# A change to a kernel

A Trainium2 kernel in raw Bass. Each change is traced through the code before it is run; then its result is given, and at the end why.

## The inputs

From the reference program:

~~~python
kernel_name = 'mk_flamingo_gated_d1_seqx_r4_0db451'
~~~

The reference program's inputs, by name, type and shape:

~~~text
x: float32 [4, 1024, 256]
ctx_1024: float32 [4, 77, 256]
itok_BxS_0_511: int32 [4, 1024]
g_xattn: float32 [1]
g_ffn: float32 [1]
L0_xattn_Wq: float32 [256, 256]
L0_xattn_Wkv: float32 [512, 256]
L0_xattn_Wo: float32 [256, 256]
L0_ffn_W_in: float32 [256, 1024]
L0_ffn_b_in: float32 [1024]
L0_ffn_W_out: float32 [1024, 256]
L0_ffn_b_out: float32 [256]
~~~

## The kernel

This version passes the check below. Parts that the changes do not touch are left out, as marked.

~~~python
from contextlib import ExitStack
import concourse.bass as bass
from concourse import mybir
P = 128
ALU = mybir.AluOpType
ACT = mybir.ActivationFunctionType
AX = mybir.AxisListType
F32 = mybir.dt.float32
F16 = mybir.dt.float16
BF16 = mybir.dt.bfloat16
I16 = mybir.dt.int16
I32 = mybir.dt.int32
LN_EPS = 1e-5
# ... lines 14 to 16 left out
NEG = -3.4028234663852886e38
POW2_BITS = 0x7F800000
HALF_TOP = 16384.0
def flamingo_kernel(nc, x, ctx_kv, seg, g_xattn, g_ffn, w_q, w_kv, w_o, w_in, b_in, w_out, b_out, out):
    NB, LQ, D = x.shape
    LKV = ctx_kv.shape[1]
    F = w_in.shape[1]
    H, HD = 16, D // 16
    KW = 4
    U = LKV + KW - 1
    C = D // P
    FC = F // P
    TB = LQ // P
    NT = NB * TB
    NP = NT // 2
# ... lines 32 to 34 left out
    with ExitStack() as ctx:
        def sem(name):
            return ctx.enter_context(nc.semaphore(name))
# ... lines 38 to 42 left out
            def put(self, name, shape, dt):
                n = size[dt]
                for d in shape[1:]:
                    n *= d
                off = (self.at + 31) // 32 * 32
                self.at = off + n
                assert self.at <= self.end, (name, self.at - self.end)
                return nc.alloc_sbuf_tensor_at(name, shape, dt, offset=off)
        HID = FC * GT * 4 * NG
        SLOT = HID // NG
        XN2T = C * NT * P * 4
        RES = NT * D * 4
        KEEP = 13824
# ... lines 56 to 59 left out
        keep_r = Region(base + HID, RES + KEEP)
# ... lines 61 to 64 left out
        xres = keep_r.put("xres", [P, NT, D], F32)
        win8 = keep_r.put("win8", [P, C, F], F16)
        wout8 = keep_r.put("wout8", [P, FC, D], F16)
        ident = keep_r.put("ident", [P, P], F32)
        ident16 = keep_r.put("ident16", [P, P], F16)
        neg = keep_r.put("neg", [P, NT, KW], F32)
        bout = keep_r.put("bout", [P, D], F32)
        bin_ = keep_r.put("bin_", [P, FC], F32)
        bin_ld = keep_r.put("bin_ld", [FC, P], F32)
        gates = keep_r.put("gates", [P, 2], F32)
        tanhs = keep_r.put("tanhs", [P, 2], F32)
        amax_win = keep_r.put("amax_win", [P, FC], F32)
        amax_wout = keep_r.put("amax_wout", [P, FC], F32)
        sc_win = keep_r.put("sc_win", [P, FC], F32)
        sc_wout = keep_r.put("sc_wout", [P, FC], F32)
        rel_wout = keep_r.put("rel_wout", [P, FC], F32)
        top_wout = keep_r.put("top_wout", [P, 3], F32)
        zscale = keep_r.put("zscale", [P, FC], F32)
        qx = keep_r.put("qx", [P, 8], F32)
        qh = keep_r.put("qh", [P, 8], F32)
        hmax = keep_r.put("hmax", [P, NG * FC // 2 + 1], F32)
# ... lines 86 to 92 stand in the diff
        wqT = a_r.put("wqT", [P, C, D], F32)
        woT = a_r.put("woT", [P, C, D], F32)
        def pair(name, shape, dt=F32):
            return [a_r.put(f"{name}{i}", shape, dt) for i in range(2)]
# ... lines 97 to 102 left out
        bn1 = a_r.put("bn1", [P, TB, 6], F32)
        mv1, ve1, rstd1 = a_r.put("mv1", [P, NT, 2], F32), a_r.put("ve1", [P, NT], F32), a_r.put("rstd1", [P, NT], F32)
        sum1, nmean1, ssq1 = a_r.put("sum1", [P, NT], F32), a_r.put("nmean1", [P, NT], F32), a_r.put("ssq1", [P, NT], F32)
        unread2 = a_r.put("unread2", [P, 4, D], BF16)
        sum2, nmean2, ssq2 = pair("sum2_", [P, 2]), pair("nmean2_", [P, 2]), pair("ssq2_", [P, 2])
        bn2 = pair("bn2_", [P, 2, 6])
        mv, ve, rstd, nbias = pair("mv", [P, 2, 2]), pair("ve", [P, 2]), pair("rstd", [P, 2]), pair("nbias", [P, 2])
        wq_sum, wq_mean = a_r.put("wq_sum", [P, C], F32), a_r.put("wq_mean", [P, C], F32)
        ctxT = a_r.put("ctxT", [P, C, NB * U], F32)
        wkvT = pre2_r.put("wkvT", [P, C, 2 * D], F32)
        seg_i = pre_r.put("seg_i", [U, NB * LQ], I32)
        late_r = Region(pre_r.at, TB * D * 2)
        unread = [late_r.put(f"unread{i}", [P, TB // 2, D], BF16) for i in range(2)]
        wkv_ld = pre_r.put("wkv_ld", [P, 2 * C, D], F32)
        ctx_ld = pre_r.put("ctx_ld", [U, NB, D], F32)
        seg_b = pre_r.put("seg_b", [U, NB * LQ], BF16)
# ... lines 119 to 124 left out
        seg_t = keep_r.put("seg_t", [P, NT], I32)
        seg_f = keep_r.put("seg_f", [P, NT], F32)
        jo = keep_r.put("jo", [U, KW], F32)
        kvp = keep_r.put("kvp", [U, 4, NB], F32)
# ... lines 129 to 138 left out
        bank45 = ctx.enter_context(nc.psum_tensor("bank45", [P, 1024], F32))
# ... lines 140 to 142 left out
        ps_t, ps_q = bank45[:, 0:512], bank45[:, 512:1024]
        ps_w, ps_y = bank67[:, 0:512], bank67[:, 512:1024]
        sc = [bank67[:, k * 2 * KW * H:(k + 1) * 2 * KW * H].rearrange("p (t o h) -> p t o h", t=2, o=KW) for k in range(2)]
        s_x = [sem(f"x_loaded{b}") for b in range(NB)]
        s_xa = sem("x_first_half_loaded")
        s_ctx, s_wkv, s_segb, s_segt = sem("ctx_loaded"), sem("wkv_loaded"), [sem(f"segb_loaded{b}") for b in range(NB)], sem("segt_loaded")
# ... lines 149 to 151 left out
        s_const = sem("consts_ready")
# ... lines 153 to 156 left out
        s_kv, s_kvscale, s_kvhi, s_kvlo = sem("kv_in_psum"), sem("kv_scales"), sem("kv_hi_ready"), sem("kv_lo_ready")
        s_oh, s_neg = sem("onehot_ready"), sem("neg_ready")
        s_winTp, s_winq, s_w8p, s_w8 = sem("winT_in_psum"), sem("win_quantised"), sem("win8_in_psum"), sem("win8_ready")
        s_wout8, s_rel = sem("wout8_ready"), sem("wout_row_ratio")
# ... lines 161 to 163 left out
        s_bn2 = sem("stats2_parts")
        s_sum1, s_nmean1, s_ssq1 = sem("x_sums"), sem("x_minus_means"), sem("x_square_sums")
        s_segc = sem("segments_clamped")
# ... lines 167 to 173 stand in the diff
        s_masked, s_smax, s_shift = sem("scores_masked"), sem("score_max"), sem("scores_shifted")
        s_exp, s_ssum, s_srec, s_p = sem("exp_ready"), sem("exp_sum"), sem("exp_sum_inv"), sem("probs_ready")
        s_vp, s_vc2 = sem("v_in_psum"), sem("v_copied")
        s_pv, s_pv2, s_o = sem("pv_products"), sem("pv_halves"), sem("o_tile_ready")
        s_oTp, s_oT, s_yp, s_x1 = sem("oT_in_psum"), sem("oT_ready"), sem("attn_out_in_psum"), sem("x1_ready")
        s_xn2, s_xn2Tp, s_xn2T = sem("xn2_ready"), sem("xn2T_in_psum"), sem("xn2T_ready")
        s_xmax = sem("xn2_max")
        s_pace = [sem("pace_vector"), sem("pace_scalar")]
        s_xall, s_qxr, s_qxs = sem("x_amax_diagonal"), sem("x_amax_in_psum"), sem("x_scale_ready")
# ... lines 183 to 192 left out
        s_base, s_out = sem("residual_stored"), sem("last_group_ready")
        s_stored = [sem("stored_even"), sem("stored_odd")]
        s_last = [sem("last_half0_stored"), sem("last_half1_stored")]
# ... lines 196 to 202 stand in the diff
            return min(u, ACT_FROM)
        ON_ACT = (3, FC - 1)
        BIN_AT = NB * U
# ... lines 206 to 211 left out
        def _(sp):
            sp.dma_start(ctx_ld[0:LKV, :, :], ctx_kv.rearrange("b j d -> j b d")).then_inc(s_ctx, 16)
            sp.dma_start(wkv_ld[:], w_kv.rearrange("(c p) d -> p c d", p=P)).then_inc(s_wkv, 16)
            sp.dma_start(xres[:, 0:TB // 2, :], x_d[0, :, 0:TB // 2, :]).then_inc(s_xa, 16)
            sp.dma_start(xres[:, TB // 2:TB, :], x_d[0, :, TB // 2:TB, :]).then_inc(s_x[0], 16)
            sp.dma_start(wo_ld[:], w_o.rearrange("(c p) d -> p c d", p=P)).then_inc(s_wo, 16)
            sp.dma_start(win_ld[:], w_in.rearrange("(c p) f -> p c f", p=P)).then_inc(s_win, 16)
            for b in range(1, NB):
                sp.dma_start(seg_i[:, b * LQ:(b + 1) * LQ], seg[b].partition_broadcast(U)).then_inc(s_segb[b], 16)
            for b in range(1, NB):
                sp.dma_start(xres[:, TB * b:TB * (b + 1), :], x_d[b]).then_inc(s_x[b], 16)
            sp.dma_start(wout_ld[:], w_out.rearrange("(c p) d -> p c d", p=P)).then_inc(s_wout, 16)
            for g in range(NG - 1):
                b, t0 = g * 4 // TB, g * 4 % TB
                sp.wait_ge(s_x1b, g + 1)
                sp.dma_start(out_d[b, :, t0:t0 + 4, :], xres[:, 4 * g:4 * g + 4, :]).then_inc(s_base, 16)
            sp.wait_ge(s_out, 1)
            sp.dma_start(out_d[NB - 1, :, TB - 4:TB - 2, :], y[(NG - 1) % 2][:, 0:2, :]).then_inc(s_last[0], 16)
# ... lines 230 to 234 left out
        def _(pool):
            pool.memset(ident[:], 0.0).then_inc(s_ident0, 1)
            pool.memset(ident16[:], 0.0).then_inc(s_ident0, 1)
# ... lines 238 to 244 stand in the diff
                                   pattern=[[-1, P]], channel_multiplier=1).then_inc(s_ident, 1)
            pool.iota(jo[:], pattern=[[1, KW]], base=0, channel_multiplier=1,
                      allow_small_or_imprecise_dtypes=True).then_inc(s_jo, 1)
            def inv_std1(n, at):
                if n < 2:
# ... lines 250 to 266 stand in the diff
                    pool.wait_ge(s_xn2, u - 1)
                pool.tensor_tensor(rstd[k][:], ve[k][:], consts[:, TB:TB + 2], ALU.pow).then_inc(s_rstd, 1)
            def weigh_v(u, k, t):
# ... lines 270 to 274 left out
                pool.tensor_tensor(v3, v3, pr[k][:, t].rearrange("p o h -> p (o h)").unsqueeze(2).broadcast_to([P, KW * H, HD]),
                                   ALU.mult).then_inc(s_pv, 1)
                pool.wait_ge(s_pv, n + 1)
                pool.tensor_tensor(v[:, 0:2, :], v[:, 0:2, :], v[:, 2:4, :], ALU.add).then_inc(s_pv2, 1)
                pool.wait_ge(s_pv2, n + 1)
# ... lines 280 to 285 stand in the diff
                if 2 <= i < NP + 1:
                    weigh_v(i - 2, k, 1)
                if 4 <= i < NP + 4:
                    inv_std2(i - 4, k)
# ... lines 290 to 298 stand in the diff
            for g in range(NG):
                v = xres[:, 4 * g:4 * g + 4, :]
                pool.wait_ge(s_xq, min(g + 3, NG + 1))
                pool.tensor_tensor(v, v, bout[:].unsqueeze(1).broadcast_to([P, 4, D]), ALU.add).then_inc(s_x1b, 1)
            pool.wait_ge(s_base, 16 * (NG - 1))
            for g in range(NG - 1):
                b, t0 = g * 4 // TB, g * 4 % TB
                pool.wait_ge(s_ys, 4 * g + 4)
                pool.dma_start(out_d[b, :, t0:t0 + 4, :], y[g % 2][:], accum_op=ALU.add).then_inc(s_stored[g % 2], 16)
        @block.scalar
        def _(act):
            act.dma_start(ctx_ld[LKV:U, :, :], ctx_kv[:, LKV - 1, :].partition_broadcast(U - LKV)).then_inc(s_ctx, 16)
            act.dma_start(bin_ld[:], b_in.rearrange("(c p) -> c p", p=P)).then_inc(s_small, 16)
            act.dma_start(wq_ld[:], w_q.rearrange("(c p) d -> p c d", p=P)).then_inc(s_wq, 16)
            act.dma_start(seg_i[:, 0:LQ], seg[0].partition_broadcast(U)).then_inc(s_segb[0], 16)
            act.dma_start(seg_t[:].rearrange("p (b t) -> p b t", b=NB), seg.rearrange("b (p t) -> p b t", p=P)).then_inc(s_segt, 16)
# ... lines 315 to 317 left out
            def copy(dst, src):
                return act.activation(dst, src, ACT.Copy)
# ... lines 320 to 323 left out
            copy(ctxT[:], bank67[:].rearrange("p (c n) -> p c n", c=C)[:, :, 0:NB * U]).then_inc(s_ctxT, 1)
# ... lines 325 to 328 left out
            for c in range(C):
                ins = act.activation(unread[0][:, c, :], wq_ld[:, c, :], ACT.Copy, accum_out=wq_sum[:, c:c + 1])
            ins.then_inc(s_wqs, 1)
            act.wait_ge(s_wqs, 1)
            act.activation(wq_mean[:], wq_sum[:], ACT.Copy, scale=-1.0 / D).then_inc(s_wqm, 1)
            act.wait_ge(s_wqm, 1)
            for c in range(C):
                ins = act.activation(wq_ld[:, c, :], wq_ld[:, c, :], ACT.Identity, bias=wq_mean[:, c:c + 1])
            ins.then_inc(s_wqc, 1)
# ... lines 338 to 341 left out
            def kv_high(b):
                act.wait_ge(s_kvscale, b + 1)
                t, c0 = kv_ap[b]
                act.activation(kvtab[:, b, 0, :], t[0:U, c0:c0 + 2 * D], ACT.Copy, scale=kvp[:, 2, b:b + 1]).then_inc(s_kvhi, 1)
            def round_win(hf):
                act.wait_ge(s_winsc, hf + 1)
                for f in range(hf * FC // 2, (hf + 1) * FC // 2):
                    at = f % (FC // 2) * D
                    ins = act.activation(w_i16[:, f, :], wide[hf][:, at:at + D], ACT.Copy, scale=sc_win[:, f:f + 1])
                ins.then_inc(s_winq, 1)
# ... lines 352 to 354 left out
            def norm2(u, k):
# ... lines 356 to 358 left out
                act.wait_ge(s_nb, u + 1)
                for t in range(2 if u < NP - 1 else 1):
                    ins = act.activation(xn2[k][:, t, :], xres[:, 2 * u + t, :], ACT.Identity,
                                         bias=nbias[k][:, t:t + 1], scale=rstd[k][:, t:t + 1])
                ins.then_inc(s_xn2, 1)
            def evac_oT(u, k):
                act.wait_ge(s_oTp, u + 1)
                if first(u, 2):
                    act.wait_ge(s_yp, u - 1)
                copy(oT[k][:].rearrange("p c n -> p (c n)"), ps_t).then_inc(s_oT, 1)
# ... lines 369 to 374 left out
            def exp(u, k):
                act.wait_ge(s_shift, u + 1)
                act.activation(sc[k], sc[k], ACT.Exp, scale=SCALE).then_inc(s_exp, 1)
            def evac_xn2T(u, k):
                act.wait_ge(s_xn2Tp, u + 1)
                hold(u)
                copy(xn2T[:, u // 2, :, k * 2 * P:(k + 1) * 2 * P], ps_t.rearrange("p (c n) -> p c n", c=C)).then_inc(s_xn2T, 1)
# ... lines 382 to 386 left out
            def evac_q(u, k):
# ... lines 388 to 390 left out
                b = u // (TB // 2)
                act.wait_ge(s_rstd1, b + 2 if b else u // (TB // 4) + 1)
                for t in range(2):
                    ins = act.activation(q[k][:, t, :], ps_q[:, t * D:(t + 1) * D], ACT.Copy,
                                         scale=rstd1[:, 2 * u + t:2 * u + t + 1])
                ins.then_inc(s_q, 1)
            def keep_win8(hf):
# ... lines 398 to 419 stand in the diff
                if n:
                    act.wait_ge(s_ssq2, n)
                for t in range(2):
                    ins = act.activation(unread2[:, t, :], xres[:, 2 * u + t, :], ACT.Copy, accum_out=sum2[k][:, t:t + 1])
                ins.then_inc(s_sum2, 1)
                act.wait_ge(s_sum2, n + 1)
                act.wait_ge(s_nb, u - 1)
                act.activation(nmean2[k][:], sum2[k][:], ACT.Copy, scale=-1.0 / D).then_inc(s_nmean2, 1)
            def squares2(u, k):
                n = u - ACT_FROM
                act.wait_ge(s_nmean2, n + 1)
                act.wait_ge(s_rstd, u - 1)
                for t in range(2):
# ... lines 433 to 445 stand in the diff
                    exp(i - 2, k)
                if on(0):
                    evac_xT(i, k)
                if on(1):
                    copy_v(i - 1, 0)
                if on(6):
                    evac_xn2T(i - 6, k)
                if on(0):
                    evac_q(i, k)
                if on(3):
                    evac_oT(i - 3, 1 - k)
                if on(5):
                    norm2(i - 5, 1 - k)
                if on(4) and on_act(i - 4):
# ... lines 460 to 500 stand in the diff
            round_win(1)
            keep_win8(1)
            act.wait_ge(s_qxs, 1)
            act.activation(qx[:, 6:7], consts[:, 0:1], ACT.Gelu)
            def gelu(g, k):
                for f in range(FC):
# ... lines 507 to 509 left out
                    act.activation(hidden[:, g, f, :], bank, ACT.Gelu, bias=bin_[:, f:f + 1],
                                   scale=zscale[:, f:f + 1]).then_inc(s_h, 1)
# ... lines 512 to 514 left out
            act.wait_ge(s_rel, 1)
            def round_h(g, k):
                for m in range(FC // 2):
# ... lines 518 to 522 left out
                    act.activation(hq[m][:, c0:2, :], hidden[:, g, 2 * m + c0:2 * m + 2, :], ACT.Copy,
                                   scale=qh[:, 3:4]).then_inc(s_hq, 1)
                    f = 2 * m + 1
                    if f in ON_ACT:
# ... lines 527 to 532 left out
                        act.activation(hhi[f][:], hq[m][:, 1, :], ACT.Copy,
                                       scale=rel_wout[:, f:f + 1]).then_inc(s_hhia, 1)
            def scale_out(g, k):
                if first(g, 2):
                    act.wait_ge(s_stored[k], 8 * g - 8 * k)
                for t in range(4):
                    act.wait_ge(s_acc, g * 4 + t + 1)
                    bank = wide[2 * k + t // 2][:, (t % 2) * 512:(t % 2) * 512 + D]
                    act.activation(y[k][:, t, :], bank, ACT.Copy, scale=qh[:, 5:6]).then_inc(s_ys, 1)
            act.activation(hq[0][:, 0, :], hidden[:, 0, 0, :], ACT.Copy, scale=qh[:, 3:4]).then_inc(s_hq0, 1)
# ... lines 543 to 551 left out
            act.dma_start(out_d[NB - 1, :, TB - 2:TB, :], y[(NG - 1) % 2][:, 2:4, :]).then_inc(s_last[1], 16)
        @block.tensor
        def _(pe):
# ... lines 555 to 576 left out
            def project_kv(b):
                t, c0 = kv_ap[b]
                for c in range(C):
                    mm = pe.matmul(t[0:U, c0:c0 + 2 * D], ctxT[:, c, b * U:(b + 1) * U], wkvT[:, c, :],
                                   start=(c == 0), stop=(c == C - 1))
                mm.then_inc(s_kv, 1)
# ... lines 583 to 619 left out
            def attn_out(u, k):
                pe.wait_ge(s_oT, u + 1)
                if first(u, 1):
                    pe.wait_ge(s_x1, u)
                project(ps_y, oT[k], woT, s_yp)
            def transpose_xn2(u, k, free):
                pe.wait_ge(s_xn2, u + 1)
                if u == NP - 1:
                    pe.wait_ge(s_xn2b, 1)
                pe.wait_ge(*free)
                for t in range(2):
                    for c in range(C):
                        mm = pe.transpose(ps_t[:, c * 2 * P + t * P:c * 2 * P + (t + 1) * P], xn2[k][:, t, c * P:(c + 1) * P], ident[:])
                mm.then_inc(s_xn2Tp, 1)
            def transpose_x(u, k):
                pe.wait_ge(s_xa if u < TB // 4 else s_x[u // (TB // 2)], 16)
                if u >= 4:
                    pe.wait_ge(s_oT, u - 3)
                elif u:
                    pe.wait_ge(s_xT, u)
                for t in range(2):
                    for c in range(C):
                        mm = pe.transpose(ps_t[:, c * 2 * P + t * P:c * 2 * P + (t + 1) * P],
                                          xres[:, 2 * u + t, c * P:(c + 1) * P], ident[:])
                mm.then_inc(s_xTp, 1)
            def queries(u, k):
# ... lines 646 to 648 left out
                project(ps_q, xT[k], wqT, s_qp)
            def step(i, k):
                on = lambda lag: lag <= i < NP + lag
                if on(0):
                    transpose_x(i, k)
# ... lines 654 to 665 stand in the diff
                    queries(i, k)
                if on(1):
                    gather_k(i - 1, 1)
                if on(3):
# ... lines 670 to 675 stand in the diff
                for f in range(FC // 2):
                    for c in range(C):
                        fc = hf * (FC // 2) + f
# ... lines 679 to 691 left out
            pe.wait_ge(s_oh, 1)
            pe.wait_ge(s_kvlo, 1)
# ... lines 694 to 696 left out
            project_kv(1)
# ... lines 698 to 702 left out
            def spread(psum, ready, done):
                pe.wait_ge(ready, 1)
                pe.matmul(psum, ones[:], diag[:], start=True, stop=True).then_inc(done, 1)
            pe.wait_ge(s_oh, 2)
            for i in range(2, NP + 1):
                if i > 2 and i % (TB // 2) == 1:
                    pe.wait_ge(s_oh, i // (TB // 2) + 2)
                step(i, i % 2)
            pe.wait_ge(s_const, 3)
            pe.wait_ge(s_q, NP)
            spread(ps_q[:, 0:P], s_wrow, s_wall)
            transpose_xn2(NP - 5, 1, (s_oT, NP - 2))
# ... lines 715 to 735 stand in the diff
                if first(g, 1):
                    pe.wait_ge(s_xq, g + 2)
                for f in range(FC):
# ... lines 739 to 744 left out
                    at = 0
                    for c in range(C):
                        for part in (xhi, xlo):
                            if isinstance(g, int) and g == 0 and f == 0:
                                pe.wait_ge(s_xhi if part is xhi else s_xq, c + 1)
                            mm = pe.matmul(bank, win8[:, c, f * P:(f + 1) * P], part[k][:, c, :],
                                           start=(at == 0), stop=(at == 2 * C - 1))
                            at += 1
# ... lines 753 to 759 left out
            spread(bank01[:, 0:P], s_hall, s_qhr)
# ... lines 761 to 786 left out
        def _(dve):
            chain = [0]
            def link(ins):
                chain[0] += 1
                ins.then_inc(s_vc, 1)
# ... lines 792 to 795 left out
            def stats1(half):
                at = slice(half * (TB // 2), (half + 1) * (TB // 2))
                dve.wait_ge(s_x[0] if half else s_xa, 16)
                for t in range(at.start, at.stop):
                    ins = dve.bn_stats(bn1[:, t, :], xres[:, t, :])
                ins.then_inc(s_bn1, 1)
                dve.wait_ge(s_bn1, half + 1)
                for t in range(at.start, at.stop):
                    ins = dve.bn_aggr(mv1[:, t, :], bn1[:, t, :])
                ins.then_inc(s_mv1, 1)
            def stats2(u, k):
                dve.wait_ge(s_x1, u + 1)
                for t in range(2):
                    ins = dve.bn_stats(bn2[k][:, t, :], xres[:, 2 * u + t, :])
                ins.then_inc(s_bn2, 1)
            def aggregate(u, k):
                dve.wait_ge(s_bn2, dve_pairs(u) + 1)
                if u >= 2:
                    dve.wait_ge(s_nb, u - 1)
                for t in range(2):
                    ins = dve.bn_aggr(mv[k][:, t, :], bn2[k][:, t, :])
                ins.then_inc(s_mv, 1)
            def norm_bias(u, k):
                dve.wait_ge(s_rstd, u + 1)
# ... lines 820 to 826 stand in the diff
                ins.then_inc(s_nb, 1)
            def qk(u, k, t):
                n = 2 * u + t
                dve.wait_ge(s_q, u + 1)
                dve.wait_ge(s_kp, n + 1)
                dve.tensor_tensor(prod[t][:], ps_k[:].rearrange("p (o d) -> p o d", o=KW),
                                  q[k][:, t, :].unsqueeze(1).broadcast_to([P, KW, D]), ALU.mult).then_inc(s_prod, 1)
            def qk_sum(u, k, t):
                n = 2 * u + t
                dve.wait_ge(s_prod, n + 1)
                dve.tensor_reduce(sc[k][:, t].rearrange("p o h -> p (o h)"),
                                  prod[t][:].rearrange("p o (h d) -> p (o h) d", h=H), AX.X, ALU.add).then_inc(s_red, 1)
            def mask(u, k):
                s3 = sc[k].rearrange("p t o h -> p (t o) h")
                dve.wait_ge(s_red, 2 * u + 2)
                dve.tensor_tensor(s3, s3, neg[:, bass.ds(2 * u, 2), :].rearrange("p t o -> p (t o)").unsqueeze(2)
                                  .broadcast_to([P, 2 * KW, H]), ALU.add).then_inc(s_masked, 1)
# ... lines 844 to 850 left out
            def exp_sum(u, k):
                dve.wait_ge(s_exp, u + 1)
                dve.tensor_reduce(ssum[k][:], sc[k].rearrange("p t o h -> p t h o"), AX.X, ALU.add).then_inc(s_ssum, 1)
# ... lines 854 to 856 left out
            def probs(u, k):
# ... lines 858 to 860 left out
                dve.tensor_tensor(pr[k][:], sc[k], srec[k][:].unsqueeze(2).broadcast_to([P, 2, KW, H]),
                                  ALU.mult).then_inc(s_p, 1)
            def weigh_last(u, k):
                dve.wait_ge(s_vp, 2 * NP)
                dve.wait_ge(s_p, NP)
                dve.tensor_tensor(prod[1][:].rearrange("p o (h d) -> p (o h) d", h=H), ps_v[:].rearrange("p (n d) -> p n d", d=HD),
                                  pr[k][:, 1].rearrange("p o h -> p (o h)").unsqueeze(2).broadcast_to([P, KW * H, HD]),
                                  ALU.mult).then_inc(s_lastpv, 1)
                dve.wait_ge(s_lastpv, 1)
                dve.wait_ge(s_oTp, u - 1)
                dve.tensor_reduce(o[k][:, 1, :], prod[1][:].rearrange("p o d -> p d o"), AX.X, ALU.add).then_inc(s_olast, 1)
            def residual(u, k):
                xv = xres[:, bass.ds(2 * u, 2), :].rearrange("p t d -> p (t d)")
                dve.wait_ge(s_yp, u + 1)
                hold(u)
                dve.scalar_tensor_tensor(out=xv, in0=ps_y, scalar=tanhs[:, 0:1], in1=xv, op0=ALU.mult,
                                         op1=ALU.add).then_inc(s_x1, 1)
# ... lines 878 to 886 left out
            def step(i, k, between=None, then=None):
                on = lambda lag: lag <= i < NP + lag
                if on(1):
                    qk(i - 1, 1 - k, 0)
                if on(2):
                    softmax_end(i - 2, k)
                if on(1):
# ... lines 894 to 900 stand in the diff
                if on(5):
# ... lines 902 to 908 stand in the diff
                if then is not None:
                    then()
                if on(5):
                    largest(i - 5, 1 - k)
                if on(1):
                    mask(i - 1, 1 - k)
                    score_max(i - 1, 1 - k)
                    shift(i - 1, 1 - k)
            def clamp_first_seg():
                dve.wait_ge(s_segb[0], 16)
                link(dve.tensor_scalar(seg_b[:, 0:LQ].rearrange("u (t p) -> u t p", t=TB),
                                       seg_i[:, 0:LQ].rearrange("u (p t) -> u t p", t=TB),
                                       float(U - 1), 0.0, ALU.min, ALU.max))
            def make_onehot(b, at):
                if b:
                    dve.wait_ge(s_segc, b)
                for off in range(KW):
                    ins = dve.tensor_scalar(onehot[:, off, at], seg_b[:, at],
                                            jo[:, off:off + 1], kvp[:, 3, b:b + 1], ALU.is_equal, ALU.mult)
                ins.then_inc(s_oh, 1)
            def batch_onehot(b):
                make_onehot(b, slice(b * LQ, (b + 1) * LQ))
            def kv_scales(b):
                v = slice(b, b + 1)
                t, c0 = kv_ap[b]
                dve.wait_ge(s_kv, b + 1)
                link(dve.tensor_reduce(kvp[:, 0, v], t[0:U, c0:c0 + 2 * D], AX.X, ALU.max, apply_absolute_value=True))
                link(dve.tensor_scalar(kvp[:, 0, v], kvp[:, 0, v], 2.0 ** -96, None, ALU.max))
                link(dve.tensor_scalar(kvp[:, 1, v].bitcast(I32), kvp[:, 0, v].bitcast(I32), POW2_BITS, None, ALU.bitwise_and))
                link(dve.tensor_scalar(kvp[:, 3, v], kvp[:, 1, v], 1.0 / HALF_TOP, None, ALU.mult))
                dve.reciprocal(kvp[:, 2, v], kvp[:, 3, v]).then_inc(s_kvscale, 1)
                dve.wait_ge(s_kvscale, b + 1)
            def kv_low(b):
                dve.wait_ge(s_kvhi, b + 1)
                t, c0 = kv_ap[b]
                dve.scalar_tensor_tensor(out=kvtab[:, b, 1, :], in0=t[0:U, c0:c0 + 2 * D], scalar=kvp[:, 2, b:b + 1],
                                         in1=kvtab[:, b, 0, :], op0=ALU.mult, op1=ALU.subtract).then_inc(s_kvlo, 1)
            def win_amax(hf):
                v = slice(hf * FC // 2, (hf + 1) * FC // 2)
                dve.wait_ge(s_winTp, hf + 1)
                link(dve.tensor_reduce(amax_win[:, v], wide[hf][:].rearrange("p (f d) -> p f d", f=FC // 2), AX.X, ALU.max,
                                       apply_absolute_value=True))
            def win_levels(hf):
                v = slice(hf * FC // 2, (hf + 1) * FC // 2)
                link(dve.tensor_scalar(amax_win[:, v], amax_win[:, v], AMAX_FLOOR, None, ALU.max))
                link(dve.reciprocal(sc_win[:, v], amax_win[:, v]))
                dve.tensor_scalar(sc_win[:, v], sc_win[:, v], W_LEVELS, None, ALU.mult).then_inc(s_winsc, 1)
            dve.wait_ge(s_jo, 1)
            stats1(0)
            clamp_first_seg()
            kv_scales(0)
            make_onehot(0, slice(0, 2 * P))
# ... lines 961 to 971 stand in the diff
                ins = dve.tensor_scalar(neg[:, :, off], seg_f[:], float(off), NEG, ALU.is_lt, ALU.mult)
            ins.then_inc(s_neg, 1)
            dve.wait_ge(s_neg, 1)
# ... lines 975 to 986 stand in the diff
                link(dve.tensor_reduce(out, psum, AX.X, ALU.max))
            def wout_amax(hf):
                v = slice(hf * FC // 2, (hf + 1) * FC // 2)
                dve.wait_ge(s_wout, 16)
                link(dve.tensor_reduce(amax_wout[:, v], wout_ld[:, v, :], AX.X, ALU.max, apply_absolute_value=True))
            def wout_levels():
                dve.wait_ge(s_ident, 2)
                link(dve.tensor_scalar(amax_wout[:], amax_wout[:], AMAX_FLOOR, None, ALU.max))
                link(dve.tensor_reduce(top_wout[:, 0:1], amax_wout[:], AX.X, ALU.max))
# ... lines 996 to 1020 stand in the diff
            win_levels(0)
            largest(NP - 3, 1)
            norm_bias(NP - 2, 0)
            win_amax(1)
            norm_bias(NP - 1, 1)
            dve.wait_ge(s_nb, NP)
            dve.wait_ge(s_xn2Tp, NP - 2)
            dve.tensor_scalar(xn2[1][:, 1, :], xres[:, 2 * NP - 1, :], rstd[1][:, 1:2], nbias[1][:, 1:2], ALU.mult,
                              ALU.add).then_inc(s_xn2b, 1)
# ... lines 1030 to 1035 left out
            dve.tensor_scalar(diag[:], ident[:], qx[:, 0:1], None, ALU.mult).then_inc(s_xall, 1)
            dve.tensor_scalar(bout[:], bout[:], tanhs[:, 1:2], None, ALU.mult).then_inc(s_bias, 1)
            top_of(ps_q[:, 0:P], s_qxr, qx[:, 1:2])
            link(dve.tensor_scalar(qx[:, 2:3], qx[:, 1:2], AMAX_FLOOR, 1.0 / A_LEVELS, ALU.max, ALU.mult))
            link(dve.reciprocal(qx[:, 3:4], qx[:, 2:3]))
            def quantise_first():
                for c in range(C):
                    dve.tensor_scalar(xr[0][:, c, :], xn2T[:, 0, c, :], qx[:, 3:4], None, ALU.mult).then_inc(s_xr, 1)
# ... lines 1044 to 1047 left out
            def quantise_x(g, k):
# ... lines 1049 to 1051 left out
                dve.tensor_scalar(xr[k][:], xn2T[:, g, :, :], qx[:, 3:4], None, ALU.mult).then_inc(s_xr, 1)
# ... lines 1053 to 1069 left out
            dve.tensor_scalar(zscale[:], amax_win[:], qx[:, 4:5], None, ALU.mult).then_inc(s_qxs, 1)
            quantise_x(1, 1)
            stage_b(0, 0)
            for f in range(FC):
                ins = dve.tensor_scalar(w_i16[:, f, :], wout_ld[:, f, :], sc_wout[:, f:f + 1], None, ALU.mult)
# ... lines 1075 to 1089 left out
            dve.tensor_scalar(diag[:], ident[:], qh[:, 0:1], None, ALU.mult).then_inc(s_hall, 1)
# ... lines 1091 to 1093 left out
            dve.tensor_scalar(qh[:, 5:6], qh[:, 2:3], qh[:, 4:5], None, ALU.mult).then_inc(s_qhs, 1)
            dve.wait_ge(s_rel, 1)
            def high(g, f):
# ... lines 1097 to 1104 left out
                dve.tensor_scalar(hhi[f][:], hq[f // 2][:, f % 2, :], rel_wout[:, f:f + 1], None,
                                  ALU.mult).then_inc(s_hhi, 1)
            def low(g, f):
# ... lines 1108 to 1111 left out
                dve.scalar_tensor_tensor(out=hlo[f][:], in0=hq[f // 2][:, f % 2, :], scalar=rel_wout[:, f:f + 1],
                                         in1=hhi[f][:], op0=ALU.mult, op1=ALU.subtract).then_inc(s_hlo, 1)
# ... lines 1114 to 1124 left out
            for hf in range(2):
# ... lines 1126 to 1128 left out
                dve.scalar_tensor_tensor(out=y[k][:, 2 * hf:2 * hf + 2, :], in0=acc, scalar=qh[:, 5:6],
                                         in1=xres[:, 4 * (NG - 1) + 2 * hf:4 * (NG - 1) + 2 * hf + 2, :], op0=ALU.mult,
                                         op1=ALU.add).then_inc(s_out, 1)
# ... lines 1132 to 1148 left out
~~~

## The check

Each version is built for the chip and then run in the instruction-level simulator with its race detector on. The run must end, and the outputs must be finite and agree with the reference within bounds. A version can fail by a data race, a semaphore race, a deadlock, NaN or inf, wrong values, a read of memory that it has not written, or a refusal by the build. The simulator fills memory that was never written with NaN and refuses most reads of bytes that still belong to an earlier tile.

## Change 1, to the kernel above

~~~diff
--- before.py
+++ after.py
@@ -86,7 +86,6 @@
         xmax = keep_r.put("xmax", [P, NP], F32)
         consts = keep_r.put("consts", [P, 16], F32)
         ones = keep_r.put("ones", [P, P], F32)
-        top = keep_r.put("top", [P, 1], F32)
         diag = keep_r.put("diag", [P, P], F32)
         onehot = a_r.put("onehot", [U, KW, NT * P], BF16)
         kvtab = a_r.put("kvtab", [U, NB, 2, 2 * D], F16)
@@ -167,7 +166,6 @@
         s_mv, s_ve, s_rstd, s_nb = sem("mean_var_ready"), sem("var_eps_ready"), sem("rstd_ready"), sem("norm_bias_ready")
         s_wqs, s_wqm, s_wqc = sem("wq_sums"), sem("wq_minus_means"), sem("wq_centred")
         s_sum2, s_nmean2, s_ssq2 = sem("x1_sums"), sem("x1_minus_means"), sem("x1_square_sums")
-        s_segr = sem("segments_from_top")
         s_xTp, s_xT = sem("xT_in_psum"), sem("xT_ready")
         s_qp, s_q = sem("q_in_psum"), sem("q_ready")
         s_kp, s_prod, s_red = sem("k_in_psum"), sem("qk_products"), sem("scores_summed")
@@ -196,7 +194,7 @@
         x_d = x.rearrange("b (p t) d -> b p t d", p=P)
         out_d = out.rearrange("b (p t) d -> b p t d", p=P)
         kv_ap = [(bank23, 0), (bank67, 512), (bank67, 512), (bank67, 512)]
-        ACT_FROM, ACT_TO = 4, NP - 2
+        ACT_FROM, ACT_TO = 8, NP - 2
         def on_act(u):
             return ACT_FROM <= u <= ACT_TO
         def dve_pairs(u):
@@ -238,7 +236,6 @@
             pool.memset(ones[:], 1.0).then_inc(s_const, 1)
             pool.memset(consts[:, 0:TB], LN_EPS).then_inc(s_const, 1)
             pool.memset(consts[:, TB:2 * TB], -0.5).then_inc(s_const, 1)
-            pool.memset(top[:], float(U - 1)).then_inc(s_const, 1)
             pool.wait_ge(s_ident0, 2)
             for m in (ident, ident16):
                 pool.affine_select(out=m[:], in_=m[:], compare_op=ALU.not_equal, fill=1.0, base=0,
@@ -250,17 +247,11 @@
                     pool.wait_ge(s_mv1, n + 1)
                     pool.tensor_tensor(ve1[:, at], mv1[:, at, 1], consts[:, 0:TB // 2], ALU.add).then_inc(s_ve1, 1)
                 else:
-                    pool.wait_ge(s_ssq1, 2 * (n - 1))
+                    pool.wait_ge(s_ssq1, 4 * (n - 1))
                     pool.tensor_scalar(ve1[:, at], ssq1[:, at], 1.0 / D, LN_EPS, ALU.mult, ALU.add).then_inc(s_ve1, 1)
                 pool.wait_ge(s_ve1, n + 1)
                 pool.tensor_tensor(rstd1[:, at], ve1[:, at], consts[:, TB:TB + at.stop - at.start], ALU.pow).then_inc(s_rstd1, 1)
             def inv_std2(u, k):
-                if on_act(u):
-                    pool.wait_ge(s_ssq2, u - ACT_FROM + 1)
-                    pool.tensor_scalar(ve[k][:], ssq2[k][:], 1.0 / D, LN_EPS, ALU.mult, ALU.add).then_inc(s_ve, 1)
-                else:
-                    pool.wait_ge(s_mv, dve_pairs(u) + 1)
-                    pool.tensor_tensor(ve[k][:], mv[k][:, :, 1], consts[:, 0:2], ALU.add).then_inc(s_ve, 1)
                 pool.wait_ge(s_ve, u + 1)
                 if u >= 2:
                     pool.wait_ge(s_nb, u - 1)
@@ -280,6 +271,11 @@
                 if first(u, 2):
                     pool.wait_ge(s_oTp, u - 1)
                 pool.tensor_tensor(o[k][:, t, :], v[:, 0, :], v[:, 1, :], ALU.add).then_inc(s_o, 1)
+            def clamp_seg(b):
+                pool.wait_ge(s_segb[b], 16)
+                pool.tensor_scalar(seg_b[:, b * LQ:(b + 1) * LQ].rearrange("u (t p) -> u t p", t=TB),
+                                   seg_i[:, b * LQ:(b + 1) * LQ].rearrange("u (p t) -> u t p", t=TB),
+                                   float(U - 1), 0.0, ALU.min, ALU.max).then_inc(s_segc, 1)
             def step(i, k):
                 if 2 <= i < NP + 2:
                     weigh_v(i - 2, k, 0)
@@ -290,9 +286,12 @@
             pool.wait_ge(s_const, 3)
             inv_std1(0, slice(0, TB // 2))
             inv_std1(1, slice(TB // 2, TB))
+            pool.wait_ge(s_oh, 2)
+            for b in range(1, NB):
+                clamp_seg(b)
             for i in range(2, NP + 4):
-                if i in (3, 6, 9):
-                    b = i // 3
+                if i in (3, 7, 11):
+                    b = (i + 1) // 4
                     inv_std1(b + 1, slice(b * TB, (b + 1) * TB))
                 step(i, i % 2)
             pool.wait_ge(s_bias, 1)
@@ -398,22 +397,33 @@
                 act.wait_ge(s_w8p, hf + 1)
                 copy(win8[:, :, hf * F // 2:(hf + 1) * F // 2],
                      bank67[:, hf * 512:(hf + 1) * 512].bitcast(F16).rearrange("p (c f) -> p c f", c=C)).then_inc(s_w8, 1)
-            def stats1(b, half):
-                n = 2 * (b - 1) + half
-                act.wait_ge(s_x[b], 16)
-                if n:
-                    act.wait_ge(s_ssq1, n)
-                at = slice(b * TB + half * (TB // 2), b * TB + (half + 1) * (TB // 2))
+            def sums1(j):
+                at = slice(TB + 2 * j, TB + 2 * j + 2)
+                act.wait_ge(s_x[at.start // TB], 16)
+                if j:
+                    act.wait_ge(s_ssq1, j)
                 for t in range(at.start, at.stop):
-                    ins = act.activation(unread[0][:, t % (TB // 2), :], xres[:, t, :], ACT.Copy, accum_out=sum1[:, t:t + 1])
+                    ins = act.activation(unread[0][:, t % 2, :], xres[:, t, :], ACT.Copy, accum_out=sum1[:, t:t + 1])
                 ins.then_inc(s_sum1, 1)
-                act.wait_ge(s_sum1, n + 1)
+                act.wait_ge(s_sum1, j + 1)
                 act.activation(nmean1[:, at], sum1[:, at], ACT.Copy, scale=-1.0 / D).then_inc(s_nmean1, 1)
-                act.wait_ge(s_nmean1, n + 1)
+            def squares1(j):
+                at = slice(TB + 2 * j, TB + 2 * j + 2)
+                act.wait_ge(s_nmean1, j + 1)
                 for t in range(at.start, at.stop):
-                    ins = act.activation(unread[1][:, t % (TB // 2), :], xres[:, t, :], ACT.Square, bias=nmean1[:, t:t + 1],
+                    ins = act.activation(unread[1][:, t % 2, :], xres[:, t, :], ACT.Square, bias=nmean1[:, t:t + 1],
                                          accum_out=ssq1[:, t:t + 1])
                 ins.then_inc(s_ssq1, 1)
+            def var_eps(u, k):
+                if u >= 2:
+                    act.wait_ge(s_rstd, u - 1)
+                if on_act(u):
+                    act.wait_ge(s_ssq2, u - ACT_FROM + 1)
+                    ins = act.activation(ve[k][:], ssq2[k][:], ACT.Identity, bias=consts[:, 0:1], scale=1.0 / D)
+                else:
+                    act.wait_ge(s_mv, dve_pairs(u) + 1)
+                    ins = act.activation(ve[k][:], mv[k][:, :, 1], ACT.Identity, bias=consts[:, 0:1])
+                ins.then_inc(s_ve, 1)
             def sums2(u, k):
                 n = u - ACT_FROM
                 act.wait_ge(s_x1, u + 1)
@@ -433,13 +443,6 @@
                     ins = act.activation(unread2[:, 2 + t, :], xres[:, 2 * u + t, :], ACT.Square, bias=nmean2[k][:, t:t + 1],
                                          accum_out=ssq2[k][:, t:t + 1])
                 ins.then_inc(s_ssq2, 1)
-            def clamp_seg(b):
-                act.wait_ge(s_segb[b], 16)
-                v = seg_b[:, b * LQ:(b + 1) * LQ]
-                act.activation(v.rearrange("u (t p) -> u t p", t=TB), seg_i[:, b * LQ:(b + 1) * LQ].rearrange("u (p t) -> u t p", t=TB),
-                               ACT.Relu, bias=top[0:U, 0:1], scale=-1.0).then_inc(s_segr, 1)
-                act.wait_ge(s_segr, b)
-                act.activation(v, v, ACT.Relu, bias=top[0:U, 0:1], scale=-1.0).then_inc(s_segc, 1)
             def step(i, k):
                 on = lambda lag: lag <= i < NP + lag
                 if on(2):
@@ -460,41 +463,53 @@
                     sums2(i - 4, k)
                 if on(1) and i < NP:
                     copy_v(i - 1, 1)
+                if 3 <= i <= 10:
+                    sums1(i + 1)
                 if on(4) and on_act(i - 4):
                     squares2(i - 4, k)
+                if on(4):
+                    var_eps(i - 4, k)
+                if 3 <= i <= 10:
+                    squares1(i + 1)
             kv_high(0)
             evac_q(0, 0)
             act.wait_ge(s_woTp, 1)
             copy(woT[:].rearrange("p c d -> p (c d)"), ps_v[:, 512:1024]).then_inc(s_woT, 1)
             step(1, 1)
-            act.wait_ge(s_const, 4)
-            clamp_seg(1)
+            sums1(0)
             kv_high(1)
+            squares1(0)
             act.wait_ge(s_gate, 48)
             act.activation(tanhs[:], gates[:], ACT.Tanh).then_inc(s_tanh, 1)
-            stats1(1, 0)
-            for i in range(2, NP + 1):
+            sums1(1)
+            squares1(1)
+            step(2, 0)
+            sums1(2)
+            squares1(2)
+            sums1(3)
+            squares1(3)
+            for i in range(3, NP + 1):
                 step(i, i % 2)
-                if i in (2, 3):
-                    kv_high(i)
-                    clamp_seg(i)
-                if 2 <= i <= 6:
-                    stats1((i + 1) // 2, (i + 1) % 2)
+                if i in (3, 4):
+                    kv_high(i - 1)
             exp(NP - 1, 1)
             evac_xn2T(NP - 5, 1)
+            evac_oT(NP - 2, 0)
             norm2(NP - 4, 0)
             sums2(NP - 3, 1)
             squares2(NP - 3, 1)
-            evac_oT(NP - 2, 0)
+            var_eps(NP - 3, 1)
             evac_xn2T(NP - 4, 0)
             evac_oT(NP - 1, 1)
             sums2(NP - 2, 0)
             squares2(NP - 2, 0)
+            var_eps(NP - 2, 0)
             norm2(NP - 3, 1)
             evac_xn2T(NP - 3, 1)
             norm2(NP - 2, 0)
+            var_eps(NP - 1, 1)
+            evac_xn2T(NP - 2, 0)
             norm2(NP - 1, 1)
-            evac_xn2T(NP - 2, 0)
             round_win(0)
             evac_xn2T(NP - 1, 1)
             keep_win8(0)
@@ -654,12 +669,6 @@
                 if on(1):
                     gather_k(i - 1, 0)
                     gather_v(i - 1, 0)
-                if i in (2, 3):
-                    pe.wait_ge(s_kvlo, i)
-                    project_kv(i)
-                if i == 4:
-                    pe.wait_ge(s_kvlo, NB)
-                    attn_out(0, 0)
                 if on(6):
                     transpose_xn2(i - 6, k, (s_xT, i + 1) if on(0) else (s_oT, i - 3))
                 if on(0):
@@ -670,6 +679,12 @@
                     transpose_o(i - 3, 1 - k, (s_xn2T, i - 5) if on(6) else (s_xT, i + 1))
                 if on(1):
                     gather_v(i - 1, 1)
+                if i in (2, 3):
+                    pe.wait_ge(s_kvlo, i)
+                    project_kv(i)
+                if i == 4:
+                    pe.wait_ge(s_kvlo, NB)
+                    attn_out(0, 0)
                 if on(3) and i > 3:
                     attn_out(i - 3, 1 - k)
             def win_T(hf):
@@ -715,21 +730,21 @@
             transpose_o(NP - 2, 0, (s_xn2T, NP - 4))
             pe.wait_ge(s_win, 16)
             pe.wait_ge(s_prod, 2 * NP)
+            attn_out(NP - 2, 0)
             win_T(0)
-            attn_out(NP - 2, 0)
             transpose_xn2(NP - 4, 0, (s_oT, NP - 1))
             transpose_o(NP - 1, 1, (s_xn2T, NP - 3))
             attn_out(NP - 1, 1)
-            transpose_xn2(NP - 3, 1, (s_oT, NP))
             pe.wait_ge(s_lastpv, 1)
             win_T(1)
+            transpose_xn2(NP - 3, 1, (s_oT, NP))
             transpose_xn2(NP - 2, 0, (s_xn2T, NP - 2))
+            transpose_xn2(NP - 1, 1, (s_xn2T, NP - 1))
+            pe.wait_ge(s_rel, 1)
+            spread(ps_q[:, 0:P], s_xall, s_qxr)
             pe.wait_ge(s_p, NP)
             win_back(0)
-            transpose_xn2(NP - 1, 1, (s_xn2T, NP - 1))
             pe.wait_ge(s_x1, NP)
-            pe.wait_ge(s_rel, 1)
-            spread(ps_q[:, 0:P], s_xall, s_qxr)
             win_back(1)
             pe.wait_ge(s_xn2T, NP)
             def expand(g, k):
@@ -820,7 +835,9 @@
                 if u >= 2:
                     dve.wait_ge(s_xn2, u - 1)
                 if on_act(u):
-                    dve.tensor_tensor(nbias[k][:], nmean2[k][:], rstd[k][:], ALU.mult).then_inc(s_nb, 1)
+                    for t in range(2):
+                        ins = dve.tensor_scalar(nbias[k][:, t:t + 1], nmean2[k][:, t:t + 1], rstd[k][:, t:t + 1], None, ALU.mult)
+                    ins.then_inc(s_nb, 1)
                     return
                 for t in range(2):
                     ins = dve.tensor_scalar(nbias[k][:, t:t + 1], mv[k][:, t, 0:1], rstd[k][:, t:t + 1], -1.0, ALU.mult, ALU.mult)
@@ -894,7 +911,7 @@
                     qk_sum(i - 1, 1 - k, 0)
                 if between is not None:
                     between()
-                if on(4):
+                if on(4) and i > 4:
                     residual(i - 4, k)
                     if not on_act(i - 4):
                         stats2(i - 4, k)
@@ -902,7 +919,7 @@
                     norm_bias(i - 5, 1 - k)
                 if on(1):
                     qk(i - 1, 1 - k, 1)
-                if on(4) and not on_act(i - 4):
+                if on(4) and i > 4 and not on_act(i - 4):
                     aggregate(i - 4, k)
                 if on(1):
                     qk_sum(i - 1, 1 - k, 1)
@@ -961,11 +978,12 @@
             kv_low(0)
             qk(0, 0, 0)
             qk_sum(0, 0, 0)
-            stats1(1)
+            kv_scales(1)
             make_onehot(0, slice(2 * P, LQ))
+            kv_low(1)
             qk(0, 0, 1)
             qk_sum(0, 0, 1)
-            kv_scales(1)
+            stats1(1)
             dve.wait_ge(s_segt, 16)
             link(dve.tensor_scalar(seg_f[:], seg_t[:], 0.0, None, ALU.max))
             for off in range(KW):
@@ -975,12 +993,10 @@
             mask(0, 0)
             score_max(0, 0)
             shift(0, 0)
-            kv_low(1)
-            step(2, 0, then=lambda: kv_scales(2))
-            kv_low(2)
+            step(2, 0)
+            step(3, 1, between=lambda: kv_scales(2), then=lambda: kv_low(2))
             batch_onehot(1)
-            step(3, 1, then=lambda: kv_scales(3))
-            kv_low(3)
+            step(4, 0, between=lambda: kv_scales(3), then=lambda: kv_low(3))
             dve.wait_ge(s_tanh, 1)
             def top_of(psum, ready, out):
                 dve.wait_ge(ready, 1)
@@ -996,25 +1012,28 @@
                 dve.tensor_scalar(diag[:], ident[:], top_wout[:, 0:1], None, ALU.mult).then_inc(s_wrow, 1)
                 link(dve.reciprocal(sc_wout[:], amax_wout[:]))
                 link(dve.tensor_scalar(sc_wout[:], sc_wout[:], W_LEVELS, None, ALU.mult))
-            for i in range(4, NP + 1):
+            residual(0, 0)
+            stats2(0, 0)
+            aggregate(0, 0)
+            for i in range(5, NP + 1):
                 step(i, i % 2)
-                if i in (4, 8):
-                    batch_onehot(i // 4 + 1)
+                if i in (6, 9):
+                    batch_onehot(i // 3)
                 if i in (NP - 5, NP - 4):
                     wout_amax(i - NP + 5)
                 if i == NP - 3:
                     wout_levels()
             softmax_end(NP - 1, 1)
             residual(NP - 3, 1)
+            weigh_last(NP - 1, 1)
             norm_bias(NP - 4, 0)
-            weigh_last(NP - 1, 1)
             top_of(ps_q[:, 0:P], s_wall, top_wout[:, 1:2])
             link(dve.reciprocal(top_wout[:, 2:3], top_wout[:, 1:2]))
             dve.tensor_scalar(rel_wout[:], amax_wout[:], top_wout[:, 2:3], None, ALU.mult).then_inc(s_rel, 1)
+            residual(NP - 2, 0)
             largest(NP - 4, 0)
-            residual(NP - 2, 0)
+            win_amax(0)
             norm_bias(NP - 3, 1)
-            win_amax(0)
             residual(NP - 1, 1)
             stats2(NP - 1, 1)
             aggregate(NP - 1, 1)
~~~

### Trace

1. The diff, hunk by hunk.
- `top` and `s_segr` go; `ACT_FROM` moves from 4 to 8.
- Pool: the `top` memset goes; `inv_std1` waits `s_ssq1` at `4 * (n - 1)`; `inv_std2` loses the writing of `ve` and its waits on `s_ssq2` and `s_mv`; `clamp_seg` arrives, after a wait on `s_oh` 2; the `inv_std1` calls move to i = 3, 7, 11.
- Scalar: `stats1` becomes `sums1`/`squares1` by pairs; `var_eps` writes `ve`; `clamp_seg` goes; `step` gains `sums1`, `var_eps`, `squares1`; `kv_high(2)` and `kv_high(3)` follow steps 3 and 4; the tail is reordered.
- Tensor: `project_kv(2)`, `project_kv(3)` and `attn_out(0, 0)` move late in their steps; the tail is reordered.
- Vector: `norm_bias` becomes per-column `tensor_scalar`; `residual`/`aggregate` skip i = 4; `kv_scales`, `kv_low`, `stats1(1)` and the onehots move; `residual(0, 0)`, `stats2(0, 0)`, `aggregate(0, 0)` follow `step(4, ...)`.

2. Shapes. `ps_t` of 512 columns viewed as C by 2P gives C = 2, D = 256. `wide[hf]` holds FC/2 * D = 1024 columns, so FC = 8. `kv_ap` has four entries, NB = 4. The new pair indices run j = 0..3 by hand and `i + 1` = 4..11 in the loop, twelve pairs for three batches, so TB = 8, NT = 32, NP = 16. `consts` of 16 columns holds 2 * TB exactly.

3. `s_const`. Is a wait now above the total? The printed increments are `ones` and two `consts` memsets, 3; Pool and PE wait 3, and the wait for 4 is gone. `var_eps` reads `consts[:, 0:1]` on Scalar without its own wait, but `evac_q(0, 0)` waits `s_rstd1` 1, which Pool raises after `pool.wait_ge(s_const, 3)`. Ordered.

4. `s_ssq1`. `inv_std1(2)` waits 4, which `squares1(0..3)` raise; n = 3 waits 8 and n = 4 waits 12, the last from `squares1(11)` at i = 10. Tiles: j = 11 gives slice 30 to 32, the end of NT. The `unread` slots are `t % 2`, inside TB // 2 = 4; rewriting them is held by `act.wait_ge(s_ssq1, j)` and, for `unread[1]`, by the chain through `s_sum1` and `s_nmean1`. Counts agree.

5. `clamp_seg` on Pool. Operands are SBUF, the same int32-to-bf16 `tensor_scalar` form as `clamp_first_seg`. `pool.wait_ge(s_segb[b], 16)` covers the load; `make_onehot(b)` waits `s_segc` b, and increments come in b order. The wait on `s_oh` 2 needs `make_onehot(0, slice(2 * P, LQ))`, which stands behind `kv_scales(1)`, which needs `s_kv` 2 from `project_kv(1)`. The lines around that call are left out; those printed need only `s_oh` 1 and `s_kvlo` 1. Nothing printed closes a cycle there.

6. The start on Vector. `kv_low(1)` waits `s_kvhi` 2, and `kv_high(1)` follows Scalar's `step(1, 1)` and `sums1(0)`. In step 1 Scalar runs `evac_xT(1)`, `copy_v(0, 0)`, `evac_q(1)`, `copy_v(0, 1)`; neither `exp` nor `var_eps` is on. The printed waits need `s_rstd1` 1, which `stats1(0)` feeds. `stats1(1)` is later, but `s_rstd1` 2 is first asked for by `evac_q(2)` in step 2. No cycle shown.

7. Step 3. Vector's `step(3, 1, between=lambda: kv_scales(2), then=lambda: kv_low(2))` needs `s_kv` 3 from `project_kv(2)` at PE step 2, which has `s_kvlo` 2. `kv_low(2)` waits `s_kvhi` 3, raised by `kv_high(2)` after Scalar's step 3. Scalar's step 3 runs `exp(1)`, needing `s_shift` 2 from Vector's step 2, then transposes, queries and `evac_oT(0)`. `on(4)` is false at i = 3, so `var_eps` does not run. Step 3 closes.

8. Step 4: can Vector reach the end of `step(4, 0, between=lambda: kv_scales(3), then=lambda: kv_low(3))`? `kv_scales(3)` needs `s_kv` 4, from `project_kv(3)` at PE step 3 after `s_kvlo` 3. Then `kv_low(3)` executes `dve.wait_ge(s_kvhi, b + 1)`, that is 4. The increments of `s_kvhi` are one for each `kv_high`: `kv_high(0)`, `kv_high(1)`, `kv_high(2)` after step 3, and `kv_high(3)` from `if i in (3, 4): kv_high(i - 1)` after `step(4, 0)`. So the fourth waits for Scalar to finish step 4.

9. Scalar step 4. `on(4)` is `4 <= i < NP + 4`, true at 4, so `var_eps(0, 0)` is issued inside the step. u = 0 is not on_act (ACT_FROM is 8), so it runs `act.wait_ge(s_mv, dve_pairs(u) + 1)`; `return min(u, ACT_FROM)` gives 0, hence `s_mv` >= 1. The only printed increment of `s_mv` is in `aggregate`. In Vector's step 4 that call is off, because `if on(4) and i > 4 and not on_act(i - 4)` is false at i = 4. The first `aggregate` is the explicit `aggregate(0, 0)`, after `step(4, ...)`, and so behind `kv_low(3)`.

10. The circle: Vector stands in `kv_low(3)` for `s_kvhi` 4; Scalar would raise it after step 4; Scalar stands in `var_eps(0, 0)` for `s_mv` 1; Vector would raise that after `kv_low(3)`. Each engine runs its own instruction stream and a wait blocks what follows it; the architecture page of the Trainium skill says the engines synchronise only through semaphores. Could a third engine break it? PE's `attn_out(0, 0)` waits `s_kvlo` 4, itself from `kv_low(3)`, and `residual(0, 0)` waits that output. PE is stuck too; Pool waits on `s_ve` 1 from the same `var_eps`. Nobody else raises `s_mv` or `s_kvhi`.

11. Remaining places, briefly. `stats2`/`aggregate` counts with ACT_FROM 8 are 8 pairs plus u = 15, and `aggregate(15)` waits 9: consistent. The `norm_bias` per-column form has legal SBUF scalars, and its increment is on the last column. In the tail, `var_eps(15)` waits `s_mv` 9 from `aggregate(NP - 1, 1)`, and stands after `norm2(NP - 2, 0)`. None of that code is reached.

12. Weighing: the moved `ve` computation and the late `kv_high(3)` form a wait cycle at step 4 that depends on no timing, since both waits are unconditional in program order. No earlier race follows from the printed lines. The forecast is that the run stops with Vector, Scalar, PE and Pool all waiting.

Verdict before the run: it deadlocks (chance of passing: 3 in 100).

### Result

The version deadlocked.

~~~text
DeadlockException: Deadlock detected!
simulate(): machine quiescent with 17 timeline(s) still parked — deadlock:
  Core 0: DVE waits for ACT, ACT waits for DVE.
  The program has branches, so an instruction said to be still to come may never run.
  Core 0: DVE is stuck at I-3602 (TensorScalarPtr, kernel.py:961): kv_hi_ready (Sem134) is 3 and must be >= 4. ACT I-749 (Activation,
~~~

## Trying a fix

Steps 8 to 10 found it: DVE's I-3602, in `kv_low(3)`, sees `kv_hi_ready` at 3 and needs 4. The message is cut after ACT I-749; by those steps ACT stands in `var_eps(0, 0)`, so `kv_high(3)` must come before it.

~~~diff
--- before.py
+++ after.py
@@ -468,4 +468,6 @@
                 if on(4) and on_act(i - 4):
                     squares2(i - 4, k)
+                if i in (3, 4):
+                    kv_high(i - 1)
                 if on(4):
                     var_eps(i - 4, k)
@@ -491,6 +493,4 @@
             for i in range(3, NP + 1):
                 step(i, i % 2)
-                if i in (3, 4):
-                    kv_high(i - 1)
             exp(NP - 1, 1)
             evac_xn2T(NP - 5, 1)
~~~

`kv_high(3)` needs `kv_scales(3)`, which Vector reaches without `s_mv`. Then `kv_low(3)`, `attn_out(0, 0)`, `residual(0, 0)` and `aggregate(0, 0)` can follow, and `var_eps(0, 0)` passes. The order and total of `s_kvhi` stay. `squares1(5)` now waits behind this chain, but Pool asks for `s_ssq1` 8 only at i = 7. The unreached later steps and reordered tail, partly left out, remain the main risk; their printed waits close. Chance of passing: 80 in 100.

The patched version passed the check.

The pass confirms that the wait cycle is gone in the simulator and that the later steps and reordered tail hold there; the patched version was not run on a chip. The patch cures the fault and keeps the change's aims. Moving `kv_high(2)` was not tested alone. It gives up `squares1(4)` running ahead of `kv_high(2)`. `squares1(5)` already stood behind `var_eps(0, 0)`; the patch adds only `kv_high(3)` ahead of it. Deferring `var_eps(0, 0)` past `kv_high(3)` would by the printed lines break the same circle; it was not run.

## Why change 1 failed

The rule, from the code: each queue runs in program order, so two queues stop for good when each awaited increment stands behind the other queue's wait.

In the first kernel `kv_high(3)` followed Scalar's step 3, and Pool, not Scalar, waited on `s_mv`, so Scalar's queue could reach that call.

A chip would hang too (not run): the Trainium skill's page on debugging hangs lists unsatisfiable semaphore waits as a cause.

The trace in hindsight. Steps 8 to 10 decided it, and they hold. Steps 5 and 6 rest partly on left-out lines around `project_kv(1)` and `copy_v`. The first result settles that doubt in part: the run got past `kv_low(1)` and `kv_low(2)`. That PE and Pool also wait, in step 10, is likely but not shown in the part of the message printed. Step 11's tail counts lay beyond the point reached; the patched version leaves them as they were, and its pass bears them out in the simulator.

To carry over. When work that waits on another engine is moved into a pipeline step, list what its own engine issues only after that work, and check whether the other engine needs any of it before it raises the awaited semaphore, especially in the trip where a guard such as `i > 4` moves the producer out.
